# A change to a kernel

A Trainium2 kernel in raw Bass. Each change is traced through the code before it is run; then its result is given, and at the end why.

## The inputs

From the reference program:

~~~python
kernel_name = 'mk_decoder_preln_d1_seqx_r4_6d44ad'
~~~

The reference program's inputs, by name, type and shape:

~~~text
x: float32 [8, 512, 512]
ctx_1024: float32 [8, 64, 256]
mask_BxS2_bf1: bool [8, 64]
L0_attn_Wq: float32 [16, 512, 32]
L0_attn_bq: float32 [16, 32]
L0_attn_Wk: float32 [16, 512, 32]
L0_attn_bk: float32 [16, 32]
L0_attn_Wv: float32 [16, 512, 32]
L0_attn_bv: float32 [16, 32]
L0_attn_Wo: float32 [512, 512]
L0_attn_bo: float32 [512]
L0_xattn_Wq: float32 [512, 2048]
L0_xattn_Wk: float32 [256, 1024]
L0_xattn_Wv: float32 [256, 1024]
L0_xattn_Wo: float32 [2048, 512]
L0_ffn_A: float32 [8, 64, 512]
L0_ffn_Bw: float32 [8, 512, 64]
L0_ffn_Wg: float32 [8, 512]
~~~

## The kernel

This version passes the check below. Parts that the changes do not touch are left out, as marked.

~~~python
import concourse.bass as bass
from concourse import mybir
from concourse.alu_op_type import AluOpType as ALU
from contextlib import ExitStack
F32 = mybir.dt.float32
F32R = mybir.dt.float32r
F16 = mybir.dt.float16
BF16 = mybir.dt.bfloat16
U8 = mybir.dt.uint8
ACT = mybir.ActivationFunctionType
AX = mybir.AxisListType.X
P = 128
B, T, D = 8, 512, 512
TT = T // P
KT = D // P
H, HD = 16, D // 16
QUADS = H * HD // P
HQ = H // QUADS
XH, XG, XD = 16, 8, 128
S = 64
DC = 256
CT = DC // P
E, R = 8, 64
# ... lines 24 to 28 left out
def product(nc, out, lhs, rhs, start, stop):
    pairs = [(lhs[0], rhs[0]), (lhs[0], rhs[1]), (lhs[1], rhs[0])]
    for n, (a, b) in enumerate(pairs):
        last = nc.tensor.matmul(out, a, b, start=start and n == 0, stop=stop and n == 2)
    return last
def wait_all(engine, *waits):
# ... lines 35 to 41 stand in the diff
    COLS = KV + 2 * HH * D
    USES, BANKS = 2 + HH * KT + BP * HH, 6
    assert USES % BANKS == 0
    BS = B * S
    with ExitStack() as ctx:
        def sb(name, shape, dt):
            return ctx.enter_context(nc.sbuf_tensor("c_" + name, shape, dt))
        def sem(name):
            return ctx.enter_context(nc.semaphore("c_" + name))
        c_raw = sb("c_raw", [P, CT, BS], F32)
        c_hi, c_lo = (sb(f"c_{n}", [P, CT, BS], F32R) for n in ("hi", "lo"))
        w_raw = sb("w_raw", [P, 2, COLS], F32)
        w_hi, w_lo = (sb(f"w_{n}", [P, 2, COLS], F32R) for n in ("hi", "lo"))
        kv_hi, kv_lo = (sb(f"kv_{n}", [P, 2, 2, BS], F32R) for n in ("hi", "lo"))
        ws_raw = sb("ws_raw", [P, 2, 4 * D], F32)
        ws_hi, ws_lo = self_split
        stats = sb("stats", [P, TT, 6], F32)
        moments = sb("moments", [P, TT, 2], F32)
        var_eps, rstd, minus_half = (sb(n, [P, TT], F32) for n in ("var_eps", "rstd", "minus_half"))
        m_out = sb("m_out", [P, B, KT, HH, S], F32)
        bank = [ctx.enter_context(nc.psum_tensor(f"c_bank{n}", [P, 512], F32)) for n in range(BANKS)]
# ... lines 63 to 73 left out
        x_loaded, stats_ready, moments_ready, var_ready = sem("x_loaded"), sem("stats_ready"), sem("moments_ready"), sem("var_ready")
# ... lines 75 to 83 left out
        def _(sp):
            sp.dma_start(c_raw[:, :, :], ctx_t).then_inc(ctx_loaded, 16)
            sp.dma_start(w_raw[:, 0, 0:KV], w_group[0, :, 0:KV]).then_inc(kv0_loaded, 16)
            sp.dma_start(w_raw[:, 0, KV:], w_group[0, :, KV:]).then_inc(w_loaded[0], 16)
            def load_self(k):
                sp.dma_start(ws_raw[:, k % 2, :], w_self[:, k, :]).then_inc(ws_loaded[k % 2], 16)
# ... lines 90 to 96 stand in the diff
                wait_all(sp, (m_by_act, n * 4 + 4), (m_by_dve, n * 4 + 4))
                sp.dma_start(m_dram[:, :, bass.ds(n, 1), :].rearrange("b p g m -> p b (g m)"),
                             m_out[:, :, :, :, :].rearrange("p b t h s -> p b (t h s)")).then_inc(m_stored, 16)
                wait_all(sp, (vw_by_act, n * 4 + 4), (vw_by_dve, n * 4 + 4))
                rows = vw_dram[:, :, bass.ds(n, 1), :].rearrange("(bp b2) (h s) g e -> b2 h s bp (g e)", b2=2, h=HH)
                for b2 in range(2):
                    for h in range(HH):
                        sp.dma_start(rows[b2, h], vw_out[b2 * S:(b2 + 1) * S, :, h, :]).then_inc(vw_stored, 16)
            sp.sem_inc(m_stored, 16)
            sp.sem_inc(vw_stored, 64)
# ... lines 107 to 179 left out
        def _(dve):
# ... lines 181 to 192 left out
            def group(n, par, self_tile=None):
# ... lines 194 to 206 left out
                dve.wait_ge(vw_stored, n * 64 + 64)
                for u in range(3 + HH * KT, USES, 2):
                    bp, h = divmod(u - 2 - HH * KT, HH)
                    dve.wait_ge(bank_full, n * USES + u + 1)
                    nc.vector.tensor_copy(vw_out[:, bp, h, :], bank[u % BANKS][:, :]).then_inc(vw_by_dve, 1)
            with dve.Fori(0, XG // 2 - 1) as i:
                for par in range(2):
# ... lines 214 to 220 stand in the diff
            dve.wait_ge(moments_ready, TT)
            nc.vector.tensor_scalar(var_eps[:, :], moments[:, :, 1], EPS, None, ALU.add).then_inc(var_ready, 1)
# ... lines 223 to 229 stand in the diff
        def _(pe):
            pe.wait_ge(ctx_lo_ready, 1)
            def group(n, par, first):
                if first:
# ... lines 234 to 236 left out
                def drained(u):
                    before, m = (u - BANKS, n) if u >= BANKS else (u - BANKS + USES, n - 1)
                    if u < BANKS and first:
                        return
                    if before < 2:
                        pe.wait_ge(kv_lo_ready, m * 2 + before + 1)
                    elif before < 2 + HH * KT:
                        pe.wait_ge((m_by_act, m_by_dve)[before % 2], m * 4 + (before - 2) // 2 + 1)
                    else:
                        pe.wait_ge((vw_by_act, vw_by_dve)[before % 2], m * 4 + (before - 2 - HH * KT) // 2 + 1)
# ... lines 247 to 271 left out
def units_of_batch():
    out = []
    for q in range(QUADS):
        for i in range(TT):
            step = max(1, TT // (i + 1)) if i < 2 else 1
            step = min(step, HQ)
            for j in range(0, HQ, step):
# ... lines 279 to 308 stand in the diff
        def pb(name):
            return ctx.enter_context(nc.psum_tensor("a_" + name, [P, 512], F32))
        def sem(name):
            return ctx.enter_context(nc.semaphore("a_" + name))
        w_hi, w_lo = self_split
        bias = sb("bias", [P, 3, QUADS], F32)
        bias_q = sb("bias_q", [P, QUADS], F32)
        bo_all = sb("bo_all", [P, D], F32)
        ident_bf = sb("ident_bf", [P, P], BF16)
        causal = sb("causal", [P, P], F32)
        causal_bf = sb("causal_bf", [P, P], BF16)
        minus_half = sb("minus_half", [P, TT], F32)
        x_res = sb("x_res", [P, TT, D], F32)
        stats = sb("stats", [P, TT, 6], F32)
        moments = sb("moments", [P, TT, 2], F32)
        beat = sb("beat", [P, TT], F32)
        var_eps = sb("var_eps", [P, TT], F32)
        rstd = sb("rstd", [P, TT], F32)
        xt_hi, xt_lo = (sb(f"xt_{n}", [P, KT, T], F32R) for n in ("hi", "lo"))
        yt_hi, yt_lo = (sb(f"yt_{n}", [P, QUADS, T], F32R) for n in ("hi", "lo"))
        qk = [sb(f"qk{n}", [P, 4, T], F32R) for n in range(2)]
        Q_LO, Q_HI, K_HI, K_LO = range(4)
        stack = [sb(f"stack{n}", [3 * HD, 2, HQ, T], F32R) for n in range(2)]
        v_rest = sb("v_rest", [P, 2, D], F32)
        v = sb("v", [P, TT, H, 3, HD], BF16)
# ... lines 334 to 340 stand in the diff
        gemm = [pb(f"gemm{n}") for n in range(2)]
        score = [pb(f"score{n}") for n in range(2)]
        turned = [pb(f"turned{n}") for n in range(2)]
        out_y = [pb(f"out_y{n}") for n in range(2)]
        small_loaded, consts_pool, consts_ready = sem("small_loaded"), sem("consts_pool"), sem("consts_ready")
        x_loaded, x_res_loaded, x_res_ready = sem("x_loaded"), sem("x_res_loaded"), sem("x_res_ready")
        var_ready, rstd_ready, xn_ready = sem("var_ready"), sem("rstd_ready"), sem("xn_ready")
        gemm_full, gemm_drained = sem("gemm_full"), sem("gemm_drained")
# ... lines 349 to 351 left out
        v1_ready, v2_ready, v_ready = sem("v1_ready"), sem("v2_ready"), sem("v_ready")
        score_full, max_ready, probs_ready = sem("score_full"), sem("max_ready"), sem("probs_ready")
        turned_full, pt_hi_ready, pt_ready = sem("turned_full"), sem("pt_hi_ready"), sem("pt_ready")
        y_full, y_summed, y_ready = sem("y_full"), sem("y_summed"), sem("y_ready")
        yt_hi_ready = sem("yt_hi_ready")
        x1_stored = sem("x1_stored")
# ... lines 358 to 452 stand in the diff
            nc.gpsimd.memset(minus_half[:, :], -0.5).then_inc(consts_pool, 1)
            pool.wait_ge(consts_pool, 2)
            nc.gpsimd.affine_select(out=causal[:, :], in_=causal[:, :], compare_op=ALU.is_ge, fill=MASKED,
                                    base=0, pattern=[[-1, P]], channel_multiplier=1).then_inc(consts_pool, 1)
            pool.wait_ge(small_loaded, 32)
            def reciprocal_deviation(b):
                pool.wait_ge(var_ready, b)
                nc.gpsimd.tensor_tensor(rstd[:, :], var_eps[:, :], minus_half[:, :], ALU.pow).then_inc(rstd_ready, 1)
# ... lines 461 to 469 stand in the diff
                                            y_sum[:, g % 2, :].rearrange("p (h d) -> p h d", h=HQ),
                                            y_rec[:, g % 2, :].unsqueeze(2).to_broadcast([P, HQ, HD]),
                                            ALU.mult).then_inc(y_ready, 1)
# ... lines 473 to 554 stand in the diff
                nc.vector.bn_aggr(moments[:, t, :], stats[:, t, :]).then_inc(moments_ready, 1)
            def ln_variance(b):
                dve.wait_ge(moments_ready, 2 * TT * b)
# ... lines 558 to 573 stand in the diff
                    q, part = divmod(n, 2)
                    dve.wait_ge(qk_hi_ready, (b * QUADS + q) * 2 + part + 1)
                    ins = nc.vector.scalar_tensor_tensor(qk[q % 2][:, (Q_LO, K_LO)[part], :], bank[:, :],
                                                         bias_q[:, q:q + 1] if part == 0 else bias[:, 1, q:q + 1],
# ... lines 578 to 670 stand in the diff
                elif kind == "v":
                    half, pair = divmod(n, 2)
                    t, k4 = divmod(k, KT)
                    col, tok = WV + half * D // 2, (pair * 2 + t) * P
# ... lines 675 to 748 stand in the diff
    PAIRS = HS // P
    MW = XG * KT * 2 * S
    assert MW == XG * D and MW == KT * 2 * D
    def neighbour(b, t, d):
        bb, tt = b + (t + d) // TT, (t + d) % TT
        if isinstance(b, int) and not 0 <= bb < B:
            return None
        return bb, tt, bb * TT + tt
    with ExitStack() as ctx:
        def sb(name, shape, dt):
            return ctx.enter_context(nc.sbuf_tensor("b_" + name, shape, dt))
        def pb(name, shape=(P, 512)):
            return ctx.enter_context(nc.psum_tensor("b_" + name, list(shape), F32))
        def sem(name):
            return ctx.enter_context(nc.semaphore("b_" + name))
        vw_raw = sb("vw_raw", [P, MW], F32)
        m_hi, m_lo = ([sb(f"m{p}_{n}", [P, MW], F32R) for p in range(2)] for n in ("hi", "lo"))
        vw_hi, vw_lo = (sb(f"vw_{n}", [P, MW], F32R) for n in ("hi", "lo"))
        we_hi, we_lo = (sb(f"we_{n}", [P, KT, 2 * D], F32R) for n in ("hi", "lo"))
        wg_raw = sb("wg_raw", [P, KT, E], F32)
        wg = sb("wg", [P, KT, 2, E], F32R)
        ident = sb("ident", [P, P], F32)
# ... lines 771 to 781 left out
        xt2_hi, xt2_lo = (sb(f"xt2_{n}", [P, KT, P], F32R) for n in ("hi", "lo"))
        xt3_hi, xt3_lo = (sb(f"xt3_{n}", [P, KT, P], F32R) for n in ("hi", "lo"))
        row_max = sb("row_max", [P, XH], F32)
# ... lines 785 to 787 left out
        probs = sb("probs", [P, XH, S], F32)
        pt_hi, pt_lo = (sb(f"pt_{n}", [P, PAIRS, P], F32R) for n in ("hi", "lo"))
# ... lines 790 to 800 left out
        ht_hi, ht_lo = (sb(f"ht_{n}", [P, KT, P], F32R) for n in ("hi", "lo"))
        turn = [pb(f"turn{n}") for n in range(3)]
        score = pb("score", (P, 2, 512))
# ... lines 804 to 817 left out
        stats_ready = {k: sem(f"stats{k}_ready") for k in (2, 3)}
# ... lines 819 to 821 left out
        xn_ready = {k: sem(f"xn{k}_ready") for k in (2, 3)}
# ... lines 823 to 825 left out
        pt_full, pt_hi_ready, pt_ready = sem("pt_full"), sem("pt_hi_ready"), sem("pt_ready")
        score_full, masked, max_ready, shifted, exp_ready = sem("score_full"), sem("masked"), sem("max_ready"), sem("shifted"), sem("exp_ready")
        sum_ready, inv_ready, scale_ready, probs_ready = sem("sum_ready"), sem("inv_ready"), sem("scale_ready"), sem("probs_ready")
# ... lines 829 to 1252 left out
def build(nc, x, mask, w_group, ctx_t, w_self, bias_self, bo, w_experts, w_gate, out):
    m_dram = nc.dram_tensor("m_dram", [B, P, XG, KT * 2 * S], F32, kind="Internal").ap()
    vw_dram = nc.dram_tensor("vw_dram", [B, P, XG, D], F32, kind="Internal").ap()
    x1_dram = nc.dram_tensor("x1_dram", [B, T, D], F32, kind="Internal").ap()
    with ExitStack() as ctx:
        shared = ctx.enter_context(nc.sbuf_tensor("shared", [P, XG * D], F32))
# ... lines 1259 to 1269 stand in the diff
    import numpy as np
    import concourse.bacc as bacc
    from concourse.bass_utils import run_bass_kernel_spmd
    def rows(a):
        return a.reshape(-1, P, a.shape[-1]).transpose(1, 0, 2)
    heads = [np.asarray(w).transpose(1, 0, 2).reshape(D, H * HD) for w in (L0_attn_Wq, L0_attn_Wk, L0_attn_Wv)]
    w_self = rows(np.concatenate(heads + [np.asarray(L0_attn_Wo)], axis=1))
    bias_self = np.stack([np.asarray(v).reshape(QUADS, P).T for v in (L0_attn_bq, L0_attn_bk, L0_attn_bv)], axis=1)
# ... lines 1278 to 1280 left out
    w_group = np.concatenate([wk, wv, wq, wo], axis=2)
    ctx_t = rows(np.asarray(ctx_1024).reshape(B * S, DC).T)
# ... lines 1283 to 1295 left out
~~~

## The check

Each version is built for the chip and then run in the instruction-level simulator with its race detector on. The run must end, and the outputs must be finite and agree with the reference within bounds. A version can fail by a data race, a semaphore race, a deadlock, NaN or inf, wrong values, a read of memory that it has not written, or a refusal by the build. The simulator fills memory that was never written with NaN and refuses most reads of bytes that still belong to an earlier tile. The race detector takes semaphore waits and drains, with what follows from them, as order. Queue order serves between TensorE's matmuls and transposes, except in the row-tile case below; on another engine it does not order a compute instruction's write after an earlier compute instruction's read, whatever the distance. It also counts as data races, when nothing orders them, two engines on one PSUM bank and 32-partition quadrant, reads included; two matmuls from different row tiles of one tiling mode into one bank and quadrant; and two Pool instructions in which different Q7 cores both read or both write the same 16 partitions, the cores being counted from each operand's start partition. A wait on an engine's compute instruction covers its earlier compute instructions. Most reads of SBUF or PSUM bytes last written under another tensor's name are refused, padding included.

## Change 1, to the kernel above

~~~diff
--- before.py
+++ after.py
@@ -35,7 +35,7 @@
     values = [v if isinstance(v, int) else engine.snap(v) for _, v in waits]
     for (sem, _), v in zip(waits, values):
         engine.wait_ge(sem, v)
-def cross_products(nc, w_group, ctx_t, m_dram, vw_dram, w_self, self_split, x, x_in, xn, ident, vw_out, vw_stored):
+def cross_products(nc, w_group, ctx_t, m_dram, vw_dram, w_self, self_split, x, xn, ident, vw_out, vw_stored):
     HH = XH // XG
     BP = B // 2
     KV = 2 * CT * XD
@@ -90,7 +90,7 @@
             load_self(0)
             sp.dma_start(w_raw[:, 1, :], w_group[1]).then_inc(w_loaded[1], 16)
             load_self(1)
-            sp.dma_start(x_in[:, :, :], x[0].rearrange("(t p) c -> p t c", p=P)).then_inc(x_loaded, 16)
+            sp.dma_start(xn[:, :, :], x[0].rearrange("(t p) c -> p t c", p=P)).then_inc(x_loaded, 16)
             sp.wait_ge(ws_lo_ready, 2)
             load_self(2)
             def store(n, par):
@@ -214,7 +214,7 @@
                     group(i * 2 + par, par)
             dve.wait_ge(x_loaded, 16)
             for t in range(TT):
-                nc.vector.bn_stats(stats[:, t, :], x_in[:, t, :]).then_inc(stats_ready, 1)
+                nc.vector.bn_stats(stats[:, t, :], xn[:, t, :]).then_inc(stats_ready, 1)
             dve.wait_ge(stats_ready, TT)
             for t in range(TT):
                 nc.vector.bn_aggr(moments[:, t, :], stats[:, t, :]).then_inc(moments_ready, 1)
@@ -223,7 +223,7 @@
             group(XG - 2, 0, 1)
             dve.wait_ge(rstd_ready, 1)
             for t in range(TT):
-                nc.vector.tensor_scalar(xn[:, t, :], x_in[:, t, :], moments[:, t, 0:1], rstd[:, t:t + 1], ALU.subtract, ALU.mult)
+                nc.vector.tensor_scalar(xn[:, t, :], xn[:, t, :], moments[:, t, 0:1], rstd[:, t:t + 1], ALU.subtract, ALU.mult)
             group(XG - 1, 1, 2)
             split_self(3)
         @block.tensor
@@ -279,30 +279,52 @@
                 out.append((q, i, list(range(j, j + step))))
     return out
 STEPS = {"xt": 1, "yt": 1, "qk": KT, "v": 2 * KT, "o": KT}
-def beside_units(uses):
-    units = len(units_of_batch()) // 2
-    passes = {"xt": 8, "yt": 8, "qk": 3, "v": 1.5, "o": 3}
-    steps = [(kind, n, k) for kind, n in uses for k in range(STEPS[kind])]
-    out, done, total = [[] for _ in range(units)], 0, sum(passes[kind] for kind, _, _ in steps)
-    unit, completed = 0, -1
-    for kind, n, k in steps:
-        unit = max(unit, int(done / total * (units - 1)))
-        if k == STEPS[kind] - 1:
-            unit = max(unit, completed + 1)
-            completed = unit
-        out[unit].append((kind, n, k))
-        done += passes[kind]
-    assert not out[-1]
+LENGTH = {"xt": 2, "yt": 2, "qk": 3, "v": 1.5, "o": 3}
+def beside_pairs(uses, pairs, front, length):
+    out, filled = [[] for _ in range(pairs)], []
+    rest = length - sum(LENGTH[kind] * STEPS[kind] for _, kind, _ in uses[:front])
+    done, pair = 0, 0
+    for at, (b, kind, n) in enumerate(uses):
+        for k in range(STEPS[kind]):
+            if at < front:
+                pair = at
+            else:
+                pair = max(pair, front + int(done / rest * (pairs - front)), filled[at - 2] + 1 if at > 1 else 0)
+                done += LENGTH[kind]
+            out[pair].append(((b, kind, n), k))
+        filled.append(pair)
     return out
-def self_attention(nc, x, self_split, bias_self, bo, x1_dram, x_in, xn, ident, vw_stored, m_dram, m_raw):
+def self_attention(nc, x, self_split, bias_self, bo, x1_dram, xn, ident, vw_stored, m_dram, m_raw):
     UNITS = units_of_batch()
     NU = len(UNITS)
     PQ = NU // QUADS
-    HU = NU // 2
+    NP = NU // 2
     GROUPS = QUADS * TT
     V3 = 3 * HD
     WQ, WK, WV, WO = (n * D for n in range(4))
     ENDS = [q * TT + i if heads[-1] == HQ - 1 else None for q, i, heads in UNITS]
+    AHEAD = [(0, "xt", k) for k in range(KT)] + [(0, *u) for u in (("qk", 0), ("qk", 1), ("v", 0), ("v", 1), ("qk", 2))]
+    def early(b):
+        ends = [(b - 1, "yt", 3)] + [(b - 1, "o", t) for t in range(TT)]
+        return [(b, *u) for u in (("qk", 3), ("v", 2), ("v", 3), ("qk", 4), ("qk", 5))] + (ends if b else [])
+    def late(b):
+        more = b + 1 < B
+        uses = [(b, "qk", 6), (b, "qk", 7)] + [(b + 1, "xt", k) for k in range(KT)] * more
+        uses += [(b + 1, "qk", 0), (b + 1, "qk", 1)] * more + [(b, "yt", 0), (b, "yt", 1)]
+        return uses + [(b + 1, "v", 0), (b + 1, "v", 1), (b + 1, "qk", 2)] * more + [(b, "yt", 2)]
+    LAST = [(B - 1, "yt", 3)] + [(B - 1, "o", t) for t in range(TT)]
+    def length(uses):
+        return sum(LENGTH[kind] * STEPS[kind] for _, kind, _ in uses)
+    BESIDE = [steps for b in range(B) for steps in (*beside_pairs(early(b), NP // 2, 1, length(early(1))),
+                                                    *beside_pairs(late(b), NP // 2, 2, length(late(0))))]
+    USES = AHEAD + [use for b in range(B) for use in early(b) + late(b)] + LAST
+    NUMBER = {use: u for u, use in enumerate(USES)}
+    FILLED = [[use for use, k in steps if k == STEPS[use[1]] - 1] for steps in BESIDE]
+    def pairs_filling(use):
+        return [g for g, uses in enumerate(FILLED) if use in uses][0]
+    for b in range(B):
+        assert all(2 * (pairs_filling((b, "qk", n)) + 2) >= b * NU + (n // 2 - 1) * PQ for n in (5, 7))
+        assert all(pairs_filling((b, "v", n)) >= b * NP + 1 for n in (2, 3))
     with ExitStack() as ctx:
         def sb(name, shape, dt):
             return ctx.enter_context(nc.sbuf_tensor("a_" + name, shape, dt))
@@ -334,7 +356,7 @@
         neg_max = sb("neg_max", [P, GROUPS * HQ], F32)
         sums = sb("sums", [P, GROUPS * HQ], F32)
         probs = sb("probs", [P, 2, T], F32)
-        pt_hi, pt_lo = (sb(f"pt_{n}", [P, 2, T], F16) for n in ("hi", "lo"))
+        pt_hi, pt_lo = (sb(f"pt_{n}", [P, 4, T], F16) for n in ("hi", "lo"))
         y_sum = sb("y_sum", [P, 2, P], F32)
         y_rec = sb("y_rec", [P, 2, HQ], F32)
         y = sb("y", [P, TT, D], F32)
@@ -358,95 +380,61 @@
         stats_ready, moments_ready = sem("stats_ready"), sem("moments_ready")
         m_loaded = sem("m_loaded")
         block = ctx.enter_context(nc.Block())
-        LATE = ([("xt", k) for k in range(KT)] + [("yt", 0), ("yt", 1), ("qk", 0), ("qk", 1), ("v", 0), ("v", 1),
-                                                  ("yt", 2), ("qk", 2), ("qk", 3)])
-        EARLY = [("v", 2), ("v", 3), ("yt", 3), ("qk", 4), ("qk", 5)] + [("o", t) for t in range(TT)] + [("qk", 6), ("qk", 7)]
-        AHEAD = [("xt", k) for k in range(KT)] + [("qk", 0), ("qk", 1), ("v", 0), ("v", 1), ("qk", 2), ("qk", 3)]
-        late, early = beside_units(LATE), beside_units(EARLY)
-        def only(steps, wanted):
-            return [[step for step in unit if wanted(step[0])] for unit in steps]
-        BESIDE = {"first": only(early, lambda kind: kind not in ("yt", "o")), "late": late, "early": early,
-                  "last": only(late, lambda kind: kind == "yt")}
-        def completed(steps):
-            return [(kind, n) for unit in steps for kind, n, k in unit if k == STEPS[kind] - 1]
-        USES = {"first": AHEAD + completed(BESIDE["first"]), "loop": completed(late) + completed(early),
-                "last": completed(BESIDE["last"]) + [("yt", 3)] + [("o", t) for t in range(TT)]}
-        FIRST, G_ALL = len(USES["first"]), len(USES["loop"])
-        assert G_ALL % 2 == 0 and FIRST % 2 == 0
-        for steps in (late, early):
-            ends = [m for m, unit in enumerate(steps) for kind, n, k in unit if kind == "qk" and n % 2 and k == KT - 1]
-            assert all(m + 1 + 1 >= (j + 1) * PQ - 1 for j, m in enumerate(ends))
-        def use_of(it, kind, n):
-            table = "first" if it is None else "last" if isinstance(it, int) and it == B - 1 else "loop"
-            u = USES[table].index((kind, n))
-            return (u if it is None else it * G_ALL + FIRST + u), gemm[u % 2]
+        TAIL_BANK = {LAST[0]: turned[0], LAST[3]: score[0], LAST[4]: score[1]}
+        for t in range(2):
+            TAIL_BANK[LAST[1 + t]] = gemm[(NUMBER[B - 1, "yt", 2] + 1 + t) % 2]
+        def bank_of(use):
+            return TAIL_BANK[use] if use in TAIL_BANK else gemm[NUMBER[use] % 2]
         def drained(use):
-            return use + 3
+            return NUMBER[use] + 1
         def values(u, part):
             half, pair = divmod(u, 2)
             return v[:, pair * 2:pair * 2 + 2, half * H // 2:(half + 1) * H // 2, part, :]
         def rest(u):
             return v_rest[:, u % 2, :].rearrange("p (t h d) -> p t h d", t=2, d=HD)
-        def next_batch(it):
-            return 0 if it is None else it + 1
-        def unit_at(b, n):
-            d = -1 if n < 0 else n // NU
-            if isinstance(b, int) and not 0 <= b + d < B:
-                return None
-            return b + d, n - d * NU
-        def halves(engine, half):
-            half(0, 0, None, BESIDE["first"], True)
-            with engine.Fori(0, B - 2) as b:
-                half(b, HU, b, BESIDE["late"], True)
-                half(b + 1, 0, b, BESIDE["early"], True)
-            half(B - 2, HU, B - 2, BESIDE["late"], False)
-            half(B - 1, 0, B - 2, BESIDE["early"], False)
-            half(B - 1, HU, B - 1, BESIDE["last"], False)
+        def pair_units(g):
+            return (2 * g, 2 * g + 1) if 0 <= g < B * NP else ()
         STACK_DMAS = 16 * 3 * HQ
         @block.sync
         def _(sp):
             def load_x(b):
-                sp.dma_start(x_in[:, :, :], x[bass.ds(b, 1)].rearrange("b (t p) c -> p (b t) c", p=P)).then_inc(x_loaded, 16)
-            def stack_quad(b, q, it):
-                sp.wait_ge(gemm_drained, drained(use_of(it, "qk", 2 * q + 1)[0]))
+                sp.dma_start(xn[:, :, :], x[b].rearrange("(t p) c -> p t c", p=P)).then_inc(x_loaded, 16)
+            def stack_quad(b, q):
+                sp.wait_ge(gemm_drained, drained((b, "qk", 2 * q + 1)))
                 st = stack[q % 2]
                 for j in range(HQ):
                     rows = slice(j * HD, (j + 1) * HD)
                     for r, (of_q, of_k) in enumerate([(Q_HI, K_HI), (Q_HI, K_LO), (Q_LO, K_HI)]):
                         sp.dma_start(raw(st[r * HD:(r + 1) * HD, :, j, :]),
                                      raw(qk[q % 2][rows, of_q:of_k + 1:of_k - of_q, :])).then_inc(stacked[q % 2], 16)
-            def store_x1(it):
+            def store_x1(b):
                 for t in range(TT):
-                    sp.wait_ge(gemm_drained, drained(use_of(it, "o", t)[0]))
-                    sp.dma_start(x1_dram[bass.ds(it, 1), t * P:(t + 1) * P, :].rearrange("b p c -> p (b c)"),
-                                 x_res[:, t, :]).then_inc(x1_stored, 16)
-            def half(b, n0, it, beside, more):
-                if n0:
-                    if more:
-                        sp.wait_ge(xn_ready, (b + 1) * TT)
-                        load_x(b + 2)
-                    sp.wait_ge(x1_stored, b * TT * 16 + 16)
-                    sp.dma_start(x_res[:, :, :], x[bass.ds(b, 1)].rearrange("b (t p) c -> p (b t) c", p=P)).then_inc(x_res_loaded, 16)
-                    if not (isinstance(b, int) and b == B - 1):
-                        stack_quad(b + 1, 0, it)
-                        stack_quad(b + 1, 1, it)
-                else:
-                    stack_quad(b, 2, it)
-                    if it is not None:
-                        store_x1(it)
-                    stack_quad(b, 3, it)
+                    sp.wait_ge(gemm_drained, drained((b, "o", t)))
+                    sp.dma_start(x1_dram[b, t * P:(t + 1) * P, :], x_res[:, t, :]).then_inc(x1_stored, 16)
             sp.dma_start(bias[:, :, :], bias_self).then_inc(small_loaded, 16)
             sp.dma_start(bo_all[:, :], bo.to_broadcast([P, D])).then_inc(small_loaded, 16)
-            sp.sem_inc(x1_stored, 16)
+            sp.wait_ge(gemm_drained, drained((0, "xt", KT - 1)))
             load_x(1)
-            stack_quad(0, 0, None)
-            stack_quad(0, 1, None)
-            halves(sp, half)
+            stack_quad(0, 0)
+            for b in range(B):
+                stack_quad(b, 1)
+                stack_quad(b, 2)
+                if b:
+                    store_x1(b - 1)
+                stack_quad(b, 3)
+                if b:
+                    sp.wait_ge(x1_stored, b * TT * 16)
+                sp.dma_start(x_res[:, :, :], x[b].rearrange("(t p) c -> p t c", p=P)).then_inc(x_res_loaded, 16)
+                if b + 2 < B:
+                    sp.wait_ge(gemm_drained, drained((b + 1, "xt", KT - 1)))
+                    load_x(b + 2)
+                if b + 1 < B:
+                    stack_quad(b + 1, 0)
             sp.wait_ge(vw_stored, XG * 64 + 64)
             sp.dma_start(m_raw, m_dram[0].rearrange("p g m -> p (g m)")).then_inc(m_loaded, 16)
             store_x1(B - 1)
             sp.wait_ge(m_loaded, 16)
-            sp.wait_ge(x1_stored, B * TT * 16 + 16)
+            sp.wait_ge(x1_stored, B * TT * 16)
         @block.gpsimd
         def _(pool):
             nc.gpsimd.memset(causal[:, :], 0.0).then_inc(consts_pool, 1)
@@ -461,9 +449,10 @@
             def values_third(b, u):
                 pool.wait_ge(v2_ready, b * 4 + u + 1)
                 nc.gpsimd.tensor_tensor(values(u, 2), rest(u), values(u, 1), ALU.subtract).then_inc(v_ready, 1)
-            def half(b, n0, it, beside, more):
-                g0 = GROUPS // 2 if n0 else 0
-                for g in range(g0, g0 + GROUPS // 2):
+            values_third(0, 0)
+            values_third(0, 1)
+            for b in range(B):
+                for g in range(GROUPS):
                     q, i = divmod(g, TT)
                     pool.wait_ge(y_summed, b * GROUPS + g + 1)
                     nc.gpsimd.tensor_tensor(y[:, i, q * P:(q + 1) * P].rearrange("p (h d) -> p h d", h=HQ),
@@ -473,82 +462,78 @@
                     if g == 1:
                         values_third(b, 2)
                         values_third(b, 3)
-                    if g == 2 and more:
+                    if g == 2 and b + 1 < B:
                         reciprocal_deviation(b + 1)
                     if g == 2 * TT + 2:
                         pool.wait_ge(x_res_loaded, b * 16 + 16)
                         nc.gpsimd.tensor_tensor(x_res[:, :, :], x_res[:, :, :], bo_all[:, :].unsqueeze(1).to_broadcast([P, TT, D]),
                                                 ALU.add).then_inc(x_res_ready, 1)
-                    if g in (3 * TT + 1, 3 * TT + 2) and not (isinstance(b, int) and b == B - 1):
+                    if g in (3 * TT + 1, 3 * TT + 2) and b + 1 < B:
                         values_third(b + 1, g - 3 * TT - 1)
-            values_third(0, 0)
-            values_third(0, 1)
-            halves(pool, half)
         @block.scalar
         def _(act):
-            def high_part(it, kind, n):
-                use, bank = use_of(it, kind, n)
-                act.wait_ge(gemm_full, use + 1)
+            def high_part(use):
+                b, kind, n = use
+                bank = bank_of(use)
+                act.wait_ge(gemm_full, NUMBER[use] + 1)
                 if kind == "xt":
                     nc.scalar.activation(xt_hi[:, n, :], bank[:, :], ACT.Copy).then_inc(xt_hi_ready, 1)
                 elif kind == "yt":
                     nc.scalar.activation(yt_hi[:, n, :], bank[:, :], ACT.Identity, bias=bias[:, 2, n:n + 1]).then_inc(yt_hi_ready, 1)
                 elif kind == "qk":
                     q, part = divmod(n, 2)
-                    b = next_batch(it)
-                    if part == 0 and not (it is None and q < 2):
+                    if part == 0 and b * 2 + q // 2:
                         act.wait_ge(stacked[q % 2], (b * 2 + q // 2) * STACK_DMAS)
                     nc.scalar.activation(qk[q % 2][:, (Q_HI, K_HI)[part], :], bank[:, :], ACT.Identity,
                                          bias=bias_q[:, q:q + 1] if part == 0 else bias[:, 1, q:q + 1]).then_inc(qk_hi_ready, 1)
                 elif kind == "v":
                     nc.scalar.activation(values(n, 0), bank[:, :].rearrange("p (t h d) -> p t h d", t=2, d=HD),
                                          ACT.Copy).then_inc(v1_ready, 1)
-            def values_second(it, n):
-                act.wait_ge(gemm_drained, drained(use_of(it, "v", n)[0]))
-                nc.scalar.activation(values(n, 1), rest(n), ACT.Copy).then_inc(v2_ready, 1)
-            def exps(b, n):
-                q, i, heads = UNITS[n]
+            def values_second(use):
+                act.wait_ge(gemm_drained, drained(use))
+                nc.scalar.activation(values(use[2], 1), rest(use[2]), ACT.Copy).then_inc(v2_ready, 1)
+            def exps(s):
+                q, i, heads = UNITS[s % NU]
                 width = (i + 1) * P
-                act.wait_ge(max_ready, b * NU + n + 1)
+                act.wait_ge(max_ready, s + 1)
                 for k, j in enumerate(heads):
                     c = (q * TT + i) * HQ + j
-                    ins = nc.scalar.activation(probs[:, n % 2, k * width:(k + 1) * width],
-                                               score[n % 2][:, k * width:(k + 1) * width], ACT.Exp,
+                    ins = nc.scalar.activation(probs[:, s % 2, k * width:(k + 1) * width],
+                                               score[s % 2][:, k * width:(k + 1) * width], ACT.Exp,
                                                bias=neg_max[:, c:c + 1], accum_out=sums[:, c:c + 1])
                 ins.then_inc(probs_ready, 1)
-            def probs_hi(b, n):
-                q, i, heads = UNITS[n]
+            def probs_hi(s):
+                q, i, heads = UNITS[s % NU]
                 width = (i + 1) * P * len(heads)
-                act.wait_ge(turned_full, b * NU + n + 1)
-                nc.scalar.activation(pt_hi[:, n % 2, 0:width], turned[n % 2][:, 0:width], ACT.Copy).then_inc(pt_hi_ready, 1)
-            def half(b, n0, it, beside, more):
-                for m in range(HU):
-                    exps(b, n0 + m)
-                    if unit_at(b, n0 + m - 1):
-                        probs_hi(*unit_at(b, n0 + m - 1))
-                    for kind, n in completed(beside[max(0, m - 1):m]):
-                        high_part(it, kind, n)
-                    for kind, n in completed(beside[max(0, m - 2):max(0, m - 1)]):
-                        if kind == "v":
-                            values_second(it, n)
-            for kind, n in AHEAD:
-                if (kind, n) == ("qk", 0):
+                act.wait_ge(turned_full, s + 1)
+                nc.scalar.activation(pt_hi[:, s % 4, 0:width], turned[s % 2][:, 0:width], ACT.Copy).then_inc(pt_hi_ready, 1)
+            for use in AHEAD:
+                if use[1:] == ("qk", 0):
                     act.wait_ge(consts_ready, 3)
-                high_part(None, kind, n)
-                if kind == "v":
-                    values_second(None, n)
-            halves(act, half)
-            probs_hi(B - 1, NU - 1)
-            high_part(B - 1, "yt", 3)
+                high_part(use)
+                if use[1] == "v":
+                    values_second(use)
+            for s in pair_units(0):
+                exps(s)
+            for g in range(B * NP):
+                for s in pair_units(g):
+                    probs_hi(s)
+                for use in FILLED[g - 1] if g else []:
+                    if use[1] == "v":
+                        values_second(use)
+                for s in pair_units(g + 1):
+                    exps(s)
+                for use in FILLED[g]:
+                    high_part(use)
+            high_part(LAST[0])
         @block.vector
         def _(dve):
-            dve.sem_inc(gemm_drained, 2)
             nc.vector.tensor_copy(ident_bf[:, :], ident[:, :]).then_inc(consts_ready, 1)
             dve.wait_ge(consts_pool, 3)
             nc.vector.tensor_copy(causal_bf[:, :], causal[:, :]).then_inc(consts_ready, 1)
             def ln_stats(b, t):
                 dve.wait_ge(x_loaded, b * 16)
-                nc.vector.bn_stats(stats[:, t, :], x_in[:, t, :]).then_inc(stats_ready, 1)
+                nc.vector.bn_stats(stats[:, t, :], xn[:, t, :]).then_inc(stats_ready, 1)
             def ln_moments(b, t):
                 dve.wait_ge(stats_ready, (b - 1) * TT + t + 1)
                 nc.vector.memset(beat[:, t:t + 1], 0.0).then_inc(moments_ready, 1)
@@ -558,16 +543,16 @@
                 nc.vector.tensor_scalar(var_eps[:, :], moments[:, :, 1], EPS, None, ALU.add).then_inc(var_ready, 1)
             def ln_normalise(b, t):
                 dve.wait_ge(rstd_ready, b)
-                nc.vector.tensor_scalar(xn[:, t, :], x_in[:, t, :], moments[:, t, 0:1], rstd[:, t:t + 1],
+                nc.vector.tensor_scalar(xn[:, t, :], xn[:, t, :], moments[:, t, 0:1], rstd[:, t:t + 1],
                                         ALU.subtract, ALU.mult).then_inc(xn_ready, 1)
-            def low_part(it, kind, n):
-                use, bank = use_of(it, kind, n)
-                b = next_batch(it)
+            def low_part(use):
+                b, kind, n = use
+                bank = bank_of(use)
                 if kind == "xt":
                     dve.wait_ge(xt_hi_ready, b * KT + n + 1)
                     ins = nc.vector.tensor_tensor(xt_lo[:, n, :], bank[:, :], raw(xt_hi[:, n, :]), ALU.subtract)
                 elif kind == "yt":
-                    dve.wait_ge(yt_hi_ready, it * QUADS + n + 1)
+                    dve.wait_ge(yt_hi_ready, b * QUADS + n + 1)
                     ins = nc.vector.scalar_tensor_tensor(yt_lo[:, n, :], bank[:, :], bias[:, 2, n:n + 1], raw(yt_hi[:, n, :]),
                                                          ALU.add, ALU.subtract)
                 elif kind == "qk":
@@ -578,93 +563,91 @@
                                                          raw(qk[q % 2][:, (Q_HI, K_HI)[part], :]), ALU.add, ALU.subtract)
                 elif kind == "v":
                     dve.wait_ge(v1_ready, b * 4 + n + 1)
-                    if not (it is None and n < 2):
+                    if b * 4 + n > 1:
                         dve.wait_ge(v_ready, b * 4 + n - 1)
                     ins = nc.vector.tensor_tensor(rest(n), bank[:, :].rearrange("p (t h d) -> p t h d", t=2, d=HD),
                                                   values(n, 0), ALU.subtract)
                 else:
                     if n == 0:
-                        dve.wait_ge(x_res_ready, it + 1)
-                    dve.wait_ge(gemm_full, use + 1)
+                        dve.wait_ge(x_res_ready, b + 1)
+                    dve.wait_ge(gemm_full, NUMBER[use] + 1)
                     ins = nc.vector.tensor_tensor(x_res[:, n, :], bank[:, :], x_res[:, n, :], ALU.add)
                 ins.then_inc(gemm_drained, 1)
-            def row_max(b, n):
-                q, i, heads = UNITS[n]
+            def row_max(s):
+                q, i, heads = UNITS[s % NU]
                 width, k = (i + 1) * P, len(heads)
                 c = (q * TT + i) * HQ + heads[0]
-                dve.wait_ge(score_full, b * NU + n + 1)
-                nc.vector.tensor_reduce(neg_max[:, c:c + k], score[n % 2][:, 0:k * width].rearrange("p (h s) -> p h s", h=k),
+                dve.wait_ge(score_full, s + 1)
+                nc.vector.tensor_reduce(neg_max[:, c:c + k], score[s % 2][:, 0:k * width].rearrange("p (h s) -> p h s", h=k),
                                         AX, ALU.max, negate=True).then_inc(max_ready, 1)
-            def probs_lo(b, n):
-                q, i, heads = UNITS[n]
+            def probs_lo(s):
+                q, i, heads = UNITS[s % NU]
                 width = (i + 1) * P * len(heads)
-                dve.wait_ge(pt_hi_ready, b * NU + n + 1)
-                nc.vector.tensor_tensor(pt_lo[:, n % 2, 0:width], turned[n % 2][:, 0:width], pt_hi[:, n % 2, 0:width],
+                dve.wait_ge(pt_hi_ready, s + 1)
+                nc.vector.tensor_tensor(pt_lo[:, s % 4, 0:width], turned[s % 2][:, 0:width], pt_hi[:, s % 4, 0:width],
                                         ALU.subtract).then_inc(pt_ready, 1)
-            def outputs(b, n):
-                g = ENDS[n]
+            def outputs(s):
+                b, g = s // NU, ENDS[s % NU]
                 if g is None:
                     return
                 dve.wait_ge(y_full, b * GROUPS + g + 1)
-                if not (isinstance(b, int) and b == 0 and g < 2):
+                if b * GROUPS + g > 1:
                     dve.wait_ge(y_ready, b * GROUPS + g - 1)
                 nc.vector.reciprocal(y_rec[:, g % 2, :], sums[:, g * HQ:(g + 1) * HQ])
                 nc.vector.tensor_reduce(y_sum[:, g % 2, :].rearrange("p (h d) -> p h d", h=HQ),
                                         out_y[g % 2][:, 0:HQ * V3].rearrange("p (h k d) -> p h d k", h=HQ, k=3),
                                         AX, ALU.add).then_inc(y_summed, 1)
-            def half(b, n0, it, beside, more):
-                for m in range(HU):
-                    if unit_at(b, n0 + m - 1):
-                        probs_lo(*unit_at(b, n0 + m - 1))
-                    for kind, n in completed(beside[max(0, m - 1):m]):
-                        low_part(it, kind, n)
-                    if unit_at(b, n0 + m - 2):
-                        outputs(*unit_at(b, n0 + m - 2))
-                    if unit_at(b, n0 + m + 2):
-                        row_max(*unit_at(b, n0 + m + 2))
-                    if n0 == 0 and more:
-                        if TT <= m < 2 * TT:
-                            ln_stats(b + 1, m - TT)
-                        if TT < m <= 2 * TT:
-                            ln_moments(b + 1, m - 1 - TT)
-                        if m == 2 * TT + 1:
-                            ln_variance(b + 1)
-                        if m >= HU - TT:
-                            ln_normalise(b + 1, m - (HU - TT))
-            for kind, n in AHEAD:
-                if (kind, n) == ("qk", 0):
+            for use in AHEAD:
+                if use[1:] == ("qk", 0):
                     dve.wait_ge(small_loaded, 32)
                     nc.vector.tensor_scalar(bias_q[:, :], bias[:, 0, :], HD ** -0.5, None, ALU.mult).then_inc(consts_ready, 1)
                     dve.wait_ge(consts_ready, 3)
-                low_part(None, kind, n)
-            row_max(0, 0)
-            row_max(0, 1)
-            halves(dve, half)
-            probs_lo(B - 1, NU - 1)
-            for n in (NU - 2, NU - 1):
-                outputs(B - 1, n)
-            low_part(B - 1, "yt", 3)
-            for t in range(TT):
-                low_part(B - 1, "o", t)
+                low_part(use)
+            for s in pair_units(0):
+                row_max(s)
+            for g in range(B * NP):
+                b, at = divmod(g, NP)
+                for s in pair_units(g - 2):
+                    outputs(s)
+                for s in pair_units(g + 1):
+                    row_max(s)
+                for s in pair_units(g):
+                    probs_lo(s)
+                for use in FILLED[g]:
+                    low_part(use)
+                if b + 1 < B:
+                    if at < TT:
+                        ln_stats(b + 1, at)
+                    if 1 <= at <= TT:
+                        ln_moments(b + 1, at - 1)
+                    if at == TT + 1:
+                        ln_variance(b + 1)
+                    if NP // 2 - TT <= at < NP // 2:
+                        ln_normalise(b + 1, at - (NP // 2 - TT))
+            for g in (B * NP - 2, B * NP - 1):
+                for s in pair_units(g):
+                    outputs(s)
+            for use in LAST:
+                low_part(use)
         @block.tensor
         def _(pe):
-            def step_of_product(it, kind, n, k):
-                use, out = use_of(it, kind, n)
+            def step_of_product(use, k):
+                b, kind, n = use
+                u, out = NUMBER[use], bank_of(use)
                 if k == 0:
-                    if kind == "xt" and it is not None:
-                        pe.wait_ge(xn_ready, (it + 1) * TT)
+                    if kind == "xt" and b:
+                        pe.wait_ge(xn_ready, b * TT)
                     if kind == "yt":
-                        pe.wait_ge(y_ready, it * GROUPS + (n + 1) * TT)
-                    if (kind, n) == ("o", 0):
-                        pe.wait_ge(gemm_drained, drained(use_of(it, "yt", QUADS - 1)[0]))
-                    pe.wait_ge(gemm_drained, drained(use - 2))
+                        pe.wait_ge(y_ready, b * GROUPS + (n + 1) * TT)
+                    if u > 1 and use not in TAIL_BANK:
+                        pe.wait_ge(gemm_drained, drained(USES[u - 2]))
                 if kind in ("xt", "yt"):
                     for t in range(TT):
                         last = nc.tensor.transpose(out[:, t * P:(t + 1) * P], (xn if kind == "xt" else y)[:, t, n * P:(n + 1) * P],
                                                    ident[:, :])
                 elif kind == "qk":
                     if n == 0:
-                        pe.wait_ge(gemm_drained, drained(use_of(it, "xt", k)[0]))
+                        pe.wait_ge(gemm_drained, drained((b, "xt", k)))
                     col = (WQ, WK)[n % 2] + n // 2 * P
                     last = product(nc, out[:, :], [w[:, k, col:col + P] for w in (w_hi, w_lo)],
                                    [xt[:, k, :] for xt in (xt_hi, xt_lo)], k == 0, k == KT - 1)
@@ -675,74 +658,93 @@
                     last = product(nc, out[:, t * D // 2:(t + 1) * D // 2], [xt[:, k4, tok:tok + P] for xt in (xt_hi, xt_lo)],
                                    [w[:, k4, col:col + D // 2] for w in (w_hi, w_lo)], k4 == 0, k4 == KT - 1)
                 else:
+                    if n == 0 or use in LAST:
+                        pe.wait_ge(gemm_drained, drained((b, "yt", k)))
                     last = product(nc, out[:, :], [yt[:, k, n * P:(n + 1) * P] for yt in (yt_hi, yt_lo)],
                                    [w[:, k, WO:WO + D] for w in (w_hi, w_lo)], k == 0, k == KT - 1)
                 if k == STEPS[kind] - 1:
                     last.then_inc(gemm_full, 1)
-            def whole_product(it, kind, n):
-                for k in range(STEPS[kind]):
-                    step_of_product(it, kind, n, k)
-            def scores(b, n):
+            def whole_product(use):
+                for k in range(STEPS[use[1]]):
+                    step_of_product(use, k)
+            def scores(s):
+                b, n = divmod(s, NU)
                 q, i, heads = UNITS[n]
                 if n % PQ == 0:
                     pe.wait_ge(stacked[q % 2], (b * 2 + q // 2 + 1) * STACK_DMAS)
+                if s > 1:
+                    pe.wait_ge(probs_ready, s - 1)
                 width = (i + 1) * P
                 st = stack[q % 2]
                 for k, j in enumerate(heads):
                     at = k * width
-                    nc.tensor.matmul(score[n % 2][:, at:at + width], st[:, 0, j, i * P:(i + 1) * P], st[:, 1, j, 0:width],
+                    nc.tensor.matmul(score[s % 2][:, at:at + width], st[:, 0, j, i * P:(i + 1) * P], st[:, 1, j, 0:width],
                                      start=k == 0, stop=False)
-                for k, j in enumerate(heads):
+            def mask(s):
+                q, i, heads = UNITS[s % NU]
+                width = (i + 1) * P
+                for k in range(len(heads)):
                     at = k * width
-                    last = nc.tensor.matmul(score[n % 2][:, at + i * P:at + width], ident_bf[:, :], causal_bf[:, :],
+                    last = nc.tensor.matmul(score[s % 2][:, at + i * P:at + width], ident_bf[:, :], causal_bf[:, :],
                                             start=False, stop=k == len(heads) - 1)
                 last.then_inc(score_full, 1)
-            def turn(b, n):
-                q, i, heads = UNITS[n]
-                pe.wait_ge(probs_ready, b * NU + n + 1)
+            def turn(s):
+                q, i, heads = UNITS[s % NU]
+                pe.wait_ge(probs_ready, s + 1)
+                if s > 1:
+                    pe.wait_ge(pt_ready, s - 1)
                 for c in range((i + 1) * len(heads)):
-                    last = nc.tensor.transpose(turned[n % 2][:, c * P:(c + 1) * P], probs[:, n % 2, c * P:(c + 1) * P],
+                    last = nc.tensor.transpose(turned[s % 2][:, c * P:(c + 1) * P], probs[:, s % 2, c * P:(c + 1) * P],
                                                ident[:, :])
                 last.then_inc(turned_full, 1)
-            def weigh(b, n):
+            def weigh(s):
+                b, n = divmod(s, NU)
                 q, i, heads = UNITS[n]
                 g = q * TT + i
-                pe.wait_ge(pt_ready, b * NU + n + 1)
+                pe.wait_ge(pt_ready, s + 1)
                 if heads[0] == 0:
-                    if not (isinstance(b, int) and b == 0 and g < 2):
+                    if b * GROUPS + g > 1:
                         pe.wait_ge(y_summed, b * GROUPS + g - 1)
                     if q % 2 == 0 and i % 2 == 0:
                         pe.wait_ge(v_ready, b * 4 + q + i // 2 + 1)
                 for k, j in enumerate(heads):
                     at = j * V3
-                    for s in range(i + 1):
-                        c = (k * (i + 1) + s) * P
-                        val = v[:, s, q * HQ + j, :, :].rearrange("p k d -> p (k d)")
-                        nc.tensor.matmul(out_y[g % 2][:, at:at + V3], pt_hi[:, n % 2, c:c + P], val,
-                                         start=s == 0, stop=False)
-                        last = nc.tensor.matmul(out_y[g % 2][:, at:at + 2 * HD], pt_lo[:, n % 2, c:c + P], val[:, 0:2 * HD],
-                                                start=False, stop=s == i)
+                    for t in range(i + 1):
+                        c = (k * (i + 1) + t) * P
+                        val = v[:, t, q * HQ + j, :, :].rearrange("p k d -> p (k d)")
+                        nc.tensor.matmul(out_y[g % 2][:, at:at + V3], pt_hi[:, s % 4, c:c + P], val,
+                                         start=t == 0, stop=False)
+                        last = nc.tensor.matmul(out_y[g % 2][:, at:at + 2 * HD], pt_lo[:, s % 4, c:c + P], val[:, 0:2 * HD],
+                                                start=False, stop=t == i)
                 if ENDS[n] is not None:
                     last.then_inc(y_full, 1)
-            def half(b, n0, it, beside, more):
-                for m in range(HU):
-                    turn(b, n0 + m)
-                    for step in beside[m]:
-                        step_of_product(it, *step)
-                    if unit_at(b, n0 + m + 2):
-                        scores(*unit_at(b, n0 + m + 2))
-                    if unit_at(b, n0 + m - 1):
-                        weigh(*unit_at(b, n0 + m - 1))
             for use in AHEAD:
-                whole_product(None, *use)
+                whole_product(use)
             pe.wait_ge(consts_ready, 3)
-            scores(0, 0)
-            scores(0, 1)
-            halves(pe, half)
-            weigh(B - 1, NU - 1)
-            whole_product(B - 1, "yt", 3)
-            for t in range(TT):
-                whole_product(B - 1, "o", t)
+            for s in pair_units(0):
+                scores(s)
+            for s in pair_units(0):
+                mask(s)
+            for g in range(B * NP):
+                for s in pair_units(g):
+                    turn(s)
+                for s in pair_units(g + 1):
+                    scores(s)
+                for s in pair_units(g + 1):
+                    mask(s)
+                for step in BESIDE[g]:
+                    step_of_product(*step)
+                for s in pair_units(g - 1):
+                    weigh(s)
+            for s in pair_units(B * NP - 1):
+                weigh(s)
+            pe.wait_ge(gemm_drained, drained((B - 1, "yt", 2)))
+            for use in LAST[1:]:
+                for k in range(KT - 1):
+                    step_of_product(use, k)
+            whole_product(LAST[0])
+            for use in LAST[1:]:
+                step_of_product(use, KT - 1)
 def cross_attention_and_experts(nc, x1_dram, m_raw, m_dram, vw_dram, mask, w_experts, w_gate, out):
     HS = XH * S
     HALF = XG // 2
@@ -1259,11 +1261,11 @@
         vw_stored = ctx.enter_context(nc.semaphore("vw_stored"))
         with ExitStack() as inner:
             self_split = [inner.enter_context(nc.sbuf_tensor(f"w_self_{n}", [P, KT, 4 * D], F32R)) for n in ("hi", "lo")]
-            x_in, xn = (inner.enter_context(nc.sbuf_tensor(n, [P, TT, D], F32)) for n in ("x_in", "xn"))
+            xn = inner.enter_context(nc.sbuf_tensor("xn", [P, TT, D], F32))
             ident = inner.enter_context(nc.sbuf_tensor("ident", [P, P], F32))
             vw_out = shared[:, :].rearrange("p (b h e) -> p b h e", b=B // 2, h=XH // XG)
-            cross_products(nc, w_group, ctx_t, m_dram, vw_dram, w_self, self_split, x, x_in, xn, ident, vw_out, vw_stored)
-            self_attention(nc, x, self_split, bias_self, bo, x1_dram, x_in, xn, ident, vw_stored, m_dram, shared[:, :])
+            cross_products(nc, w_group, ctx_t, m_dram, vw_dram, w_self, self_split, x, xn, ident, vw_out, vw_stored)
+            self_attention(nc, x, self_split, bias_self, bo, x1_dram, xn, ident, vw_stored, m_dram, shared[:, :])
         cross_attention_and_experts(nc, x1_dram, shared, m_dram, vw_dram, mask, w_experts, w_gate, out)
 def kernel(x, ctx_1024, mask_BxS2_bf1, L0_attn_Wq, L0_attn_bq, L0_attn_Wk, L0_attn_bk, L0_attn_Wv, L0_attn_bv, L0_attn_Wo,
            L0_attn_bo, L0_xattn_Wq, L0_xattn_Wk, L0_xattn_Wv, L0_xattn_Wo, L0_ffn_A, L0_ffn_Bw, L0_ffn_Wg):
~~~

### Trace

1. The hunks, in diff order.
 - `cross_products` and `load_self` area: `x_in` is dropped; the DMA, `bn_stats` and the normalising `tensor_scalar` all use `xn`, in place.
 - `beside_units` becomes `beside_pairs`, with `LENGTH`, `front` and `length`.
 - `self_attention` gets `AHEAD`, `early`, `late`, `LAST`, `USES`, `NUMBER`, `FILLED`, and two asserts on qk and v.
 - `pt_hi`, `pt_lo` grow from 2 to 4 slots.
 - The runtime loops go; `TAIL_BANK` and `drained = NUMBER + 1` come in; semaphore offsets (+2 on `gemm_drained`, +16 on `x1_stored`) go.
 - The sync and Pool streams become plain loops over the batches; the Scalar, Vector and Tensor streams are rewritten around pairs g of units 2g, 2g+1.
 - `x_in` leaves the allocation in `build`.

2. Constants. H=16, HD=32, HQ=4, QUADS=4, TT=4. `units_of_batch` gives per quad: i=0 one unit (step 4), i=1 two, i=2 four, i=3 four. So PQ=11, NU=44, NP=22, each half 11 pairs. Within quad q the groups i=0..3 end at units 11q+0, +2, +6, +10. Space: `x_in` frees 8 KiB per partition and the two pt tiles add 4 KiB together, so no space question arises.

3. Is the in-place `xn` safe? `load_x(b)` writes `xn` after `drained((b-1, "xt", KT-1))`, so PE's transposes have finished. `ln_stats` waits `x_loaded`; `ln_normalise` overwrites after `rstd_ready`, which follows `var_ready`, `moments_ready` and `stats_ready`, hence after every `bn_stats` read. PE waits `xn_ready`. In `cross_products` the same chain runs through `rstd_ready`; the middle of it is in lines left out. The new DMA target has the name that later reads use. No fault here.

4. PSUM and probs slots for pairs, PE order at g: turn(g), scores and mask(g+1), BESIDE[g], weigh(g-1). `scores` waits `probs_ready` s-1, so exps(s-2) has left score[s%2]. `turn` waits `pt_ready` s-1, so probs_lo(s-2) has left turned[s%2]. exps(s) overwrites probs slot s%2 after probs_hi(s-2) waited `turned_full`. pt slot s%4: probs_hi(s) waits turn(s), which PE runs after weigh(s-4) and after pt_ready s-1. All four are ordered by waits plus completion on PE, whose matmuls complete in program order according to the Trainium skill's TensorE page.

5. The placement in a normal early half: `early(1)` lasts 3·12 + 2·12 + 2 + 4·12 = 110, rest 98 over 10 pairs. Fills: qk3 pair 0, v2 2, v3 3, qk4 4, qk5 5, yt3 5, o0 7, o1 8, o2 9, o3 10. The asserts hold: 2·(5+2)=14 ≥ 11, and v at ≥ 1. yt3 of the previous batch at pair 5 waits group 15, whose unit 43 is weighed at pair 0 of this batch. That is earlier, so it can be met.

6. A normal late half: `late(0)` lasts 24 (qk6, qk7) + 8 (xt) + 24 (qk0, qk1) + 4 (yt0, yt1) + 24 (v0, v1) + 12 (qk2) + 2 (yt2) = 98, rest 74 over 9 pairs. Fills: qk6 0, qk7 1, xt0 and xt1 2, xt2 and xt3 3, qk0 4, qk1 5, yt0 5, yt1 6, v0 7, v1 9, qk2 10, yt2 10.
 `step_of_product` waits `y_ready` b*GROUPS + (n+1)*TT. For yt2 that means groups to 11; group 11 ends at unit 32, pair 16, weighed by PE at relative g=17. yt2 stands at relative g=11+10=21, so it can be met. yt1 at g=17 needs unit 21, pair 10, weighed at 11. Stack reuse: qk1 of the next batch fills at g=16, and 2·(16+2)=36 ≥ 33, so quad 2's scores are already issued.

7. The last late half, b=7. `more` is False, so `late(7)` is only qk6, qk7, yt0, yt1, yt2. It is still placed with `length(late(0))`, rest 74. By hand in `beside_pairs`:
 - at 0: qk6, pair 0. at 1: qk7, pair 1.
 - at 2: yt0, done 0: max(1, 2+0, filled[0]+1=1) = 2; done becomes 2.
 - at 3: yt1, int(2/74·9)=0: max(2, 2, filled[1]+1=2) = 2; done becomes 4.
 - at 4: yt2, int(4/74·9)=0: max(2, 2, filled[2]+1=3) = 3.
 The removed xt, qk and v steps no longer push `done` forward, so yt2 moves from pair 10 to pair 3. That is relative g=14, absolute g = 7·22+14 = 168.

8. Can PE pass yt2 there? At g=168, BESIDE holds the (7, "yt", 2) step, and PE executes `pe.wait_ge(y_ready, b * GROUPS + (n + 1) * TT)` = 112+12 = 124. `y_ready` is incremented only by Pool's multiply, once per group, after `pool.wait_ge(y_summed, b * GROUPS + g + 1)`. `y_summed` comes from `outputs`, which waits `y_full`, which the last matmul of `weigh` increments. Group 8 of batch 7 (q=2, i=0) ends at unit 22, relative pair 11, weighed at 12; group 9 at unit 24, pair 12, weighed at 13. Group 10 ends at unit 28, pair 14, weighed at 15. Group 11 ends at unit 32, pair 16, weighed at 17. So PE sits at iteration 14 needing count 124, while at most 122 can be reached from the weighs already issued. The weighs of 15 and 17 are later in the same PE stream.

9. Could anything else supply the two counts? Pool has no other `y_ready` increment, and no reset is printed. Reordering does not help: PE's stream is in order and a wait blocks what follows. The asserts look only at qk 5 and 7 and v 2 and 3, not yt, so the build's Python lets this through. yt1 at relative g=13 needs groups to 7, unit 21, weighed at 11, so it passes; yt2 is the one stuck. Vector, Scalar and sync then wait behind PE for ever.

10. Remaining places. In the tail PE issues k=0..2 of the four o products, then yt3, then k=3; `gemm_full` comes yt3 first, then o0..o3, matching `NUMBER`. Banks: yt3 in turned[0], o0 and o1 in the two gemm banks after the wait on yt2, o2 and o3 in the score banks; all distinct. Counting without the old offsets is consistent: `drained` is NUMBER+1 and the Vector stream follows USES order; `x1_stored` reaches 64 per batch. stacked grows 192 per quad and the qk writes wait the former quad. None of this precedes the stop with a fault.

11. Forecast: batches 0 to 6 should run clean, and in batch 7 PE should stop on the `y_ready` wait of yt2 at pair 168, on every schedule, with counts that only later PE instructions can produce. That is a deadlock, and no earlier race was found on the printed lines.

Verdict before the run: it deadlocks (chance of passing: 3 in 100).

### Result

The version deadlocked.

~~~text
DeadlockException: Deadlock detected!
simulate(): machine quiescent with 29 timeline(s) still parked — deadlock:
  core 0 I-1498: parked on SemWait { wait: SyncWait { sync_type: semaphore, id: 139, ant_name: Some("a_gemm_drained"), wait_mode: sem_ge_imm, wait_value: Some(189), wait_reg: None }, receive_overhead_ns: 0 }
  core 0 I-15041: parked on SemWait { wait: SyncWait { sync_type: semaphore, id: 155, ant_name: Some("a_y_ready"), wait_mode: sem_ge_imm, wait_value: Some(124), wait_reg: None }, receive_overhead_ns: 12 }
  core 0 I-1853: parked on SemWait { wait: SyncWait { sync_type: semaphore, id: 154, ant_name: Some("a_y_summed"), wait_mode: sem_ge_imm, wait_value: Some(123), wait_reg: None }, receive_overhead_ns: 35 }
  core 0 I-3819: parked on SemWait { wait: SyncWait { sync_type: semaphore, id: 138, ant_name: Some("a_gemm_full"), wait_mode: sem_ge_imm, wait_value: Some(187), wait_reg: None }, receive_overhead_ns: 8 }
[cut]
~~~

## Trying a fix

Step 8 found this fault. I-15041 is parked on `a_y_ready` at 124, the tensor engine's wait for (7, "yt", 2); I-1853's `a_y_summed` at 123 is Pool's for group 10. The message is cut. Step 7's `length(late(0))` must become the half's own length.

~~~diff
--- before.py
+++ after.py
@@ -317,5 +317,5 @@
         return sum(LENGTH[kind] * STEPS[kind] for _, kind, _ in uses)
     BESIDE = [steps for b in range(B) for steps in (*beside_pairs(early(b), NP // 2, 1, length(early(1))),
-                                                    *beside_pairs(late(b), NP // 2, 2, length(late(0))))]
+                                                    *beside_pairs(late(b), NP // 2, 2, length(late(b))))]
     USES = AHEAD + [use for b in range(B) for use in early(b) + late(b)] + LAST
     NUMBER = {use: u for u, use in enumerate(USES)}
~~~

For b = 7 the length is 30 and `rest` is 6, so yt0, yt1 and yt2 land at pairs 2, 5 and 8 of the half. The last is relative g = 19, after the weigh of unit 32 at 17. Batches 0 to 6 keep their placement, since `late(b)` has one length there. The number and order of uses stay. The risk left is the tail with its borrowed banks, which the deadlock kept from running. Chance of passing: 88 in 100.

The patched version passed the check.

The passing run confirms that the stop at yt2 is gone and that the tail with its borrowed banks holds under the check; the patched version was not run on a chip. The patch cures the fault and gives up nothing of the change: only batch 7's yt steps can move. `early(0)` is still paced by `length(early(1))`, harmlessly: its five uses are of the same kinds and numbers as the first five of `early(1)`, so they land in the same pairs of the half. An assert on yt pairs, beside those on qk and v, would guard the placement.

## Why change 1 failed

One engine's stream must not wait for counts that its own later instructions feed; this follows from the code's in-order streams. Before the change, `only(late, lambda kind: kind == "yt")` filtered a half that had already been placed in full, so the last yt steps kept their late units. On a chip such a wait cannot be met either; the Trainium skill's page on debugging hangs lists unsatisfiable waits as a cause. Chip not run.

The trace in hindsight. The forecast was right. Steps 7 and 8 decided it, and they hold: the hand run of `beside_pairs` and the count of weighs already issued. The result settles that batches 0 to 6 passed their yt waits and that batch 7's yt1 did too, since the parked wait is yt2's. Step 3 leaned on left-out lines for the middle of the `cross_products` chain. The tail that step 10 checked never ran in the failing version; the patched version ran it and passed.

To carry over. When a scheduler spreads steps by their share of a fixed length, place by hand the shortened last batch too. Check that no wait's count depends, directly or through other engines, on instructions that follow the wait in the waiting engine's own stream.
